# A change to a kernel

A Trainium2 kernel in raw Bass. Each change is traced through the code before it is run; then its result is given, and at the end why.

## The inputs

From the reference program:

~~~python
kernel_name = 'mk_lm_tower_d1_tok_ids1024_r4_4e2a29'
~~~

The reference program's inputs, by name, type and shape:

~~~text
x: int32 [4, 512]
L0_tok_weight: float32 [256, 50257]
L0_tok_bias: float32 [256]
L0_attn_x_r: float32 [1, 1, 256]
L0_attn_x_w: float32 [1, 1, 256]
L0_attn_x_k: float32 [1, 1, 256]
L0_attn_x_v: float32 [1, 1, 256]
L0_attn_x_a: float32 [1, 1, 256]
L0_attn_x_g: float32 [1, 1, 256]
L0_attn_w0: float32 [1, 1, 256]
L0_attn_w1: float32 [256, 64]
L0_attn_w2: float32 [64, 256]
L0_attn_a0: float32 [1, 1, 256]
L0_attn_a1: float32 [256, 64]
L0_attn_a2: float32 [64, 256]
L0_attn_v0: float32 [1, 1, 256]
L0_attn_v1: float32 [256, 32]
L0_attn_v2: float32 [32, 256]
L0_attn_g1: float32 [256, 128]
L0_attn_g2: float32 [128, 256]
L0_attn_k_k: float32 [1, 1, 256]
L0_attn_k_a: float32 [1, 1, 256]
L0_attn_r_k: float32 [4, 64]
L0_attn_Wr: float32 [256, 256]
L0_attn_Wk: float32 [256, 256]
L0_attn_Wv: float32 [256, 256]
L0_attn_Wo: float32 [256, 256]
L0_attn_ln_w: float32 [256]
L0_attn_ln_b: float32 [256]
L0_ffn_w_red: float32 [256, 16]
L0_ffn_wg: float32 [8, 16]
L0_ffn_W1: float32 [8, 256, 512]
L0_ffn_b1: float32 [8, 512]
L0_ffn_W2: float32 [8, 512, 256]
L0_ffn_b2: float32 [8, 256]
~~~

## The kernel

This version passes the check below. Parts that the changes do not touch are left out, as marked.

~~~python
import functools
from contextlib import ExitStack
import concourse.bass as bass
from concourse import mybir
F32 = mybir.dt.float32
U32 = mybir.dt.uint32
ALU = mybir.AluOpType
ACT = mybir.ActivationFunctionType
AX = mybir.AxisListType
B, T, C = 4, 512, 256
H, HS = 4, 64
L = 32
TILES = T // L
CH = 2
SLABS = TILES // CH
BLK = CH * B
NT = BLK * L
UN = CH * H
GR = 2 * H
SL = CH * L
E, HID, G = 8, 512, 16
HC = HID // 128
# ... lines 23 to 38 stand in the diff
          ("before", 128), ("tile_rows", TILES), ("tile_no", SORTED), ("slots", 128), ("row_no", TILES), ("spare_no", SORTED), ("mixes", 2 * len(MIXES)), ("headed", 2 * len(HEADED)), ("r_k_of", H),
# ... lines 40 to 47 stand in the diff
            if 0 <= turn + ahead < SLABS:
                yield step, turn + ahead
def build(nc, table, tokens, tok_bias, consts, W, w1, w2, a1, a2, v1, v2, g1, g2, w_red, wg, W1, W2, b2, kept, out):
    ctx = ExitStack()
    with ctx:
# ... lines 53 to 59 stand in the diff
            for d in dims:
                n *= d
            flat = arena[:, at[0]:at[0] + n]
            at[0] += n
            assert at[0] <= WORDS, at[0]
            if len(dims) == 1:
                return flat
            names = "abcdef"[:len(dims)]
            return flat.rearrange(f"p ({' '.join(names)}) -> p {' '.join(names)}",
                                  **{k: d for k, d in zip(names[:-1], dims[:-1])})
# ... lines 70 to 77 left out
        less_k_a, less_mean, vmean, less_least, lifted_least = carve(2), carve(CH), carve(UN), carve(1), carve(1)
        ln_w, ln_b = cst["ln_rows"][:, 0:C], cst["ln_rows"][:, C:2 * C]
        stats = carve(CH, 6)
        stats2 = carve(TILES, 6)
        moments, moments2 = carve(CH, 2), carve(TILES, 2)
        stdev, rstd = carve(CH), carve(CH)
# ... lines 84 to 86 left out
        zero_row = carve(C)
# ... lines 88 to 96 stand in the diff
        mix = [carve(2, NT) for _ in range(3)]
# ... lines 98 to 111 stand in the diff
        ysq, yn, z = carve(CH, C), carve(CH, C), carve(CH, C)
        yvar, yrs = carve(UN), carve(UN)
        zT = carve(2, NT)
# ... lines 115 to 121 stand in the diff
        ones_sb, keep_e = carve(128), carve(E * TILES)
# ... lines 123 to 128 stand in the diff
        place_e, place_f, slot_f, first_f = carve(TILES, E), carve(TILES), carve(TILES), carve(TILES)
# ... lines 130 to 141 left out
        ps = ctx.enter_context(nc.psum_tensor("ps", [128, 8, 512], F32))
# ... lines 143 to 154 left out
        def after(engine, name, n, most=None):
            if n > 0:
                engine.wait_ge(s[name], n if most is None else min(n, most))
        def quarter(b):
            return slice(L * b, L * b + L)
        def half(e):
            return slice(HS * e, HS * e + HS)
        def by_group(x):
            return x.rearrange("p (g c t) -> p g c t", g=GR, c=CH)
        def pair(x, h2):
            return x[:, h2 * NT:(h2 + 1) * NT]
        def chunk(x, h2, c):
            return x[:, h2 * NT + c * 128:h2 * NT + (c + 1) * 128]
        def flat(x):
            return x.rearrange("p a b -> p (a b)")
        def per_unit(x):
            return x.rearrange("p c (h i) -> p (c h) i", h=H)
        @block.sync
        def _(sp):
# ... lines 174 to 187 left out
            def keep(i):
                of = kept[1 + i * CH * 128:1 + (i + 1) * CH * 128, :].rearrange("(c p) (w x) -> p c w x", p=128, w=2)
                sp.wait_ge(s["slab_ok"], i + 1)
                sp.dma_start(of[:, :, 1, :], res[:, i * CH:(i + 1) * CH, :]).then_inc(s["res_kept"], 16)
                sp.wait_ge(s["xn2_ok"], i + 1)
                sp.dma_start(of[:, :, 0, :], xn2[:, i * CH:(i + 1) * CH, :]).then_inc(s["xn2_kept"], 16)
# ... lines 194 to 202 stand in the diff
                e = sp.value_load(owner[0:1, q:q + 1], min_val=0, max_val=E - 1)
                sp.dma_start(W1_s[q % WB], W1[bass.ds(e, 1)].rearrange("e p x -> (e p) x")).then_inc(s[f"w1_in{q % WB}"], 16)
            sp.wait_ge(s["owner_u"], 1)
# ... lines 206 to 208 left out
        def _(pool):
# ... lines 210 to 215 left out
                                        ).then_inc(s[f"rows_in{t // CH}" if t < 2 * CH else "rows_in"], 16)
# ... lines 217 to 223 stand in the diff
                    P.tensor_tensor(rows, rows, bias_rows.unsqueeze(1).broadcast_to([128, CH, C]), ALU.add).then_inc(s["res_ok"], 1)
                elif step == "P.lv":
                    pool.wait_ge(s["v_ok"], n)
                    P.tensor_tensor(v2nd, v, v, ALU.subtract).then_inc(s["vd_ok"], 1)
                elif step == "P.vga":
                    pool.wait_ge(s["vg_ok"], n)
                    pool.wait_ge(s["vd_ok"], n)
                    P.tensor_tensor(v2nd, v2nd, vgate, ALU.mult).then_inc(s["vs_ok"], 1)
# ... lines 232 to 241 stand in the diff
                    pool.wait_ge(s["rtv_ok"], n)
# ... lines 243 to 255 stand in the diff
                                        in_offset=bass.IndirectOffsetOnAxis(ap=rows_u[:, q:q + 1], axis=0)
# ... lines 257 to 272 left out
        def _(act):
            A = nc.scalar
            A.preload_act_table_set("natural_log_exp_and_others")
# ... lines 276 to 282 stand in the diff
                    act.wait_ge(s["sd1_ok"], n)
                    A.activation(rstd[:, 0:CH], stdev[:, 0:CH], ACT.Exp, scale=-0.5).then_inc(s["rstd1_ok"], 1)
# ... lines 285 to 289 left out
                elif step == "F.xT":
# ... lines 291 to 293 left out
                    act.wait_ge(s["xT_ps"], n)
# ... lines 295 to 300 stand in the diff
                        last = A.activation(pair(kk, h2), pair(ps[:, 1, :], h2), ACT.Identity, scale=head_of["k_k"][:, h2:h2 + 1])
# ... lines 302 to 335 left out
                elif step == "P.g":
                    act.wait_ge(s["g_ps"], n)
# ... lines 338 to 345 stand in the diff
                elif step == "P.norm":
# ... lines 347 to 352 left out
                elif step == "P.rt":
                    act.wait_ge(s["rt_ps"], n)
                    after(act, "rtv_ok", i)
# ... lines 356 to 377 stand in the diff
                elif step == "O.red":
# ... lines 379 to 382 left out
                elif step == "N.rs":
                    rows = slice(i * CH, (i + 1) * CH)
# ... lines 385 to 407 left out
                elif step == "E.fold" and i == EARLY:
                    act.wait_ge(s["wl_ps"], 1)
                    A.copy(flat(wl), ps[:, 0, 0:2 * E]).then_inc(s["wl_ok"], 1)
# ... lines 411 to 417 stand in the diff
            A.preload_act_table_set("gelu_and_others")
# ... lines 419 to 436 left out
        def _(dve):
# ... lines 438 to 448 left out
            V.memset(state, 0.0)
# ... lines 450 to 457 stand in the diff
            V.tensor_scalar(less_k_a, head_of["k_a"], -1.0, 1.0, ALU.mult, ALU.add).then_inc(s["zeroed"], 1)
# ... lines 459 to 461 left out
            def mixed(j):
                for p in range(2):
                    last = V.scalar_tensor_tensor(out=mix[j % 3][:, p, :], in0=xx[:, p].rearrange("p b t -> p (b t)"),
                                                  scalar=mixed_by[MIXES[j]][:, p:p + 1],
                                                  in1=xT[:, p, 1:CH + 1, :].rearrange("p c t -> p (c t)"),
# ... lines 467 to 473 stand in the diff
                    V.tensor_tensor(xn, res[:, i * CH:(i + 1) * CH, :], bias_rows.unsqueeze(1).broadcast_to([128, CH, C]), ALU.add).then_inc(s["biased"], 1)
# ... lines 475 to 504 left out
                elif step == "P.key":
# ... lines 506 to 509 left out
                    V.scalar_tensor_tensor(out=bn, in0=kk, scalar=-1.0, in1=iclr, op0=ALU.mult, op1=ALU.mult).then_inc(s["key_ok"], 1)
# ... lines 511 to 520 stand in the diff
                    dve.wait_ge(s["invp_ok"], n)
                    V.tensor_tensor(kP, k, invp, ALU.mult).then_inc(s["kP_ok"], 1)
                elif step == "P.bP":
                    V.tensor_tensor(bP, bn, invp, ALU.mult).then_inc(s["bP_ok"], 1)
                elif step == "P.vc":
                    dve.wait_ge(s["v2_ok"], n)
                    V.reduce_sum(vsum, per_unit(v2nd), axis=AX.X).then_inc(s["vsum_ok"], 1)
# ... lines 528 to 533 stand in the diff
                    V.tensor_tensor(n_b[par], ps[:, 2, :].rearrange("p (u x) -> p u x", u=UN), within, ALU.mult).then_inc(s["nb_ok"], 1)
# ... lines 535 to 541 left out
                elif step == "Q.X0":
                    dve.wait_ge(s["x_ps"], 4 * i + 1)
                    V.tensor_tensor(y_t, ps[:, 4, 0:UN * L].rearrange("p (u t) -> p u t", u=UN),
# ... lines 545 to 551 stand in the diff
                    dve.wait_ge(s["x_ps"], 4 * i + 2)
                    V.tensor_tensor(y_t, ps[:, 4, 0:UN * L].rearrange("p (u t) -> p u t", u=UN),
# ... lines 554 to 560 stand in the diff
                    dve.wait_ge(s["x_ps"], 4 * i + 3)
                    V.tensor_tensor(y_t, ps[:, 4, 0:UN * L].rearrange("p (u t) -> p u t", u=UN),
# ... lines 563 to 569 stand in the diff
                    dve.wait_ge(s["x_ps"], 4 * i + 4)
                    V.tensor_tensor(y_t, ps[:, 4, 0:UN * L].rearrange("p (u t) -> p u t", u=UN),
# ... lines 572 to 578 stand in the diff
                elif step == "Q.S1":
# ... lines 580 to 586 stand in the diff
                    V.reduce_sum(yvar, per_unit(ysq), axis=AX.X).then_inc(s["yvar_ok"], 1)
                elif step == "O.yn":
# ... lines 589 to 591 left out
                elif step == "O.add":
                    dve.wait_ge(s["res_ok"], n)
                    dve.wait_ge(s["o_ps"], n)
                    rows = res[:, i * CH:(i + 1) * CH, :].rearrange("p t c -> p (t c)")
                    V.tensor_tensor(rows, ps[:, 7, :], rows, ALU.add).then_inc(s["slab_ok"], 1)
# ... lines 597 to 636 left out
# ... lines 637 to 643 stand in the diff
            dve.wait_ge(s["tot_ps"], 1)
            V.tensor_tensor_scan(upto_t.rearrange("p e t -> p (e t)"), keep_e, ps[:, 4, 128:256], 0.0, ALU.mult, ALU.add).then_inc(s["route"], 1)
# ... lines 646 to 722 left out
        def _(pe):
# ... lines 724 to 742 left out
            def to_tokens(src, bank):
                for c in range(CH):
# ... lines 745 to 752 stand in the diff
                    after(pe, "lv_ok", i)
# ... lines 754 to 763 left out
                elif step == "P.r":
# ... lines 765 to 768 left out
                    headed(w_sb["r"], mix[1], 2).then_inc(s["r_ps"], 1)
                elif step == "P.v":
# ... lines 771 to 780 stand in the diff
                elif step == "P.lwa":
# ... lines 782 to 825 left out
                elif step == "P.M":
                    pe.wait_ge(s["bP_ok"], n)
                    for hp in range(2):
                        for part, (src, bank) in enumerate(((bP, 2), (kP, 3))):
                            if hp:
                                pe.wait_ge(s["m_half"], 2 * i + part + 1)
                            for c in range(CH):
                                for h in (hp, hp + 2):
# ... lines 834 to 1042 stand in the diff
                    last.then_inc(s["zT_ps"], 1)
                elif step[:3] == "R.T" and i == SLABS - 1:
# ... lines 1045 to 1071 left out
                elif step == "O.out":
# ... lines 1073 to 1079 stand in the diff
# ... lines 1080 to 1131 left out
    P = "L0_attn_"
# ... lines 1133 to 1187 left out
~~~

## The check

Each version is built for the chip and then run in the instruction-level simulator with its race detector on. The run must end, and the outputs must be finite and agree with the reference within bounds. A version can fail by a data race, a semaphore race, a deadlock, NaN or inf, wrong values, a read of memory that it has not written, or a refusal by the build. The simulator fills memory that was never written with NaN and refuses most reads of bytes that still belong to an earlier tile.

## Change 1, to the kernel above

~~~diff
--- before.py
+++ after.py
@@ -23,16 +23,25 @@
 FT = 4
 FN = FT * 128
 WB, XB = 3, 4
+DEEP = 3
 ROUTE = """scan_t more start tiles end base passed start2 place place2 place3 place_int slot_int slot base_no of_tile owner owner2 esum score spare""".split()
 SORTED = TILES + E - 1
 DECAY = -0.6065306597126334
 LIFT, LN2 = 20, 0.6931471805599453
 LN_EPS, GN_EPS, KEY_LEAST = 1e-5, 0.00064, 1e-24
-ORDER = """Q.X0:0 F.xn:2 P.norm:1 O.red:-1 R.T0:0 Q.T0:0 P.v:1 R.L0:0 Q.X1:0 P.lv:1 R.T1:0 Q.T1:0 P.lwa:1 R.L1:0 F.xT:2 O.yn:-1 N.st:-2
-Q.X2:0 P.vga:1 R.T2:0 F.xx:2 Q.T2:0 R.L2:0 P.key:1 P.wup:1 Q.W0:0 O.zT:-1 P.lg:1 N.rs:-2 Q.X3:0 R.T3:0 P.cum:1 P.vc:1 N.lm:-2 P.decay:1 N.xn:-2
-R.T6:-1 Q.T3:0 P.rt:1 R.L3:0 Q.A0:0 P.kP:1 P.ar:1 P.tokk:1 P.bP:1 Q.S0:0 R.T4:0 P.k:2 P.M:1 F.stats:3 F.rstd:3 P.q:1 O.out:-1 R.L6:-1 R.L4:0
-Q.W1:0 P.g:1 O.add:-1 R.T5:0 Q.A1:0 P.tokb:1 P.masks:1 Q.S1:0 R.L5:0 O.sq:0 P.r:2 R.T7:-2 R.L7:-2 E.norm:0 E.turn:0 E.fold:0""".split()
+PE_ORDER = """Q.X1:0 F.xT:2 Q.A0:-1 Q.T1:0 R.T4:-1 R.L2:-1 P.vga:1 Q.S0:-1 Q.X2:0 P.wup:1 P.lg:1 P.cum:1 O.out:-2 Q.W1:-1 Q.T2:0
+Q.A1:-1 P.rt:1 P.tokk:1 P.k:2 R.T0:0 Q.X3:0 Q.S1:-1 Q.T3:0 P.M:1 R.L3:-1 R.T1:0 R.T2:0 R.T5:-1 P.tokb:1 R.L0:0 P.g:1
+P.r:2 P.v:2 E.turn:0 P.norm:2 E.fold:0 R.T7:-3 R.L4:-1 Q.X0:1 R.L1:0 Q.W0:0 R.T3:0 P.lv:2 Q.T0:1 P.lwa:2 R.L5:-1
+R.T6:-1 O.zT:-1 R.L7:-3 R.L6:-2""".split()
+ACT_ORDER = """R.T2:-1 R.T5:-2 R.T7:-4 E.turn:-1 R.T6:-2 F.xn:2 E.fold:-1 Q.W0:-1 P.norm:1 P.lv:1 R.T3:-1 P.lwa:1 F.xT:2 O.zT:-2
+Q.A0:-1 P.vga:1 P.wup:1 P.lg:1 P.decay:1 Q.W1:-1 P.rt:1 Q.A1:-1 P.k:2 N.rs:-2 P.tokk:1 R.T4:-1 R.T0:0 O.sq:-1 F.rstd:3
+R.T1:0 O.red:-1 P.tokb:1 E.norm:1 N.xn:-2 P.r:2 P.g:1 P.v:2""".split()
+DVE_ORDER = """R.L6:-3 E.norm:1 Q.X1:0 Q.T1:0 F.xx:2 R.L0:-1 R.L3:-2 Q.S0:-1 P.key:1 Q.X2:0 R.L4:-2 P.vc:1 P.kP:1 O.add:-2 N.st:-2
+R.L1:-1 Q.T2:0 P.ar:1 P.k:2 P.bP:1 Q.X3:0 F.stats:3 R.L2:-1 N.lm:-2 O.red:-1 Q.S1:-1 Q.T3:0 R.L7:-3 P.masks:1 F.xn:3
+E.turn:0 O.yn:-1 P.r:2 R.L5:-2 Q.X0:1 P.v:2 Q.T0:1 P.lv:2""".split()
+POOL_ORDER = """P.vc:1 P.q:1 O.yn:-1 P.g:1 P.lv:2 F.stats:0 P.vga:2""".split()
 EARLY = 2
+ROUNDS_X, ROUNDS_T = ["Q.X0", "Q.X1", "Q.X2", "Q.X3"], ["Q.T0", "Q.T1", "Q.T2", "Q.T3"]
 MIXES = ["x_k", "x_r", "x_v", "x_w", "x_a", "x_g"]
 HEADED = ["k_k", "k_a", "a0"]
 CONSTS = [("ident", 128), ("ones_bd", 128), ("tri", B * SL), ("within", 2 * L), ("pairs", L), ("eye", L), ("low", 4 * L), ("iota", E),
@@ -40,8 +49,8 @@
           ("ln_rows", 2 * C)]
 def routed(step):
     return ROUTE.index(step) + 1
-def turns():
-    steps = [(step[:step.index(":")], int(step[step.index(":") + 1:])) for step in ORDER]
+def turns(order):
+    steps = [(step[:step.index(":")], int(step[step.index(":") + 1:])) for step in order]
     least, most = min(ahead for _, ahead in steps), max(ahead for _, ahead in steps)
     for turn in range(-most, SLABS - least):
         for step, ahead in steps:
@@ -53,7 +62,7 @@
         def sem(name):
             return ctx.enter_context(nc.semaphore(name))
         at = [0]
-        WORDS = 52000
+        WORDS = 53000
         arena = ctx.enter_context(nc.sbuf_tensor("arena", [128, WORDS], F32))
         def carve(*dims):
             n = 1
@@ -88,9 +97,10 @@
         ident = cst["ident"]
         shared = at[0]
         bias_rows = carve(C)
-        w_sb = {k: carve(2, C) for k in "rkvo"}
+        w_sb = {k: carve(2, C) for k in "rkv"}
         w1_sb, a1_sb, v1_sb, g1_sb = carve(2, 64), carve(2, 64), carve(2, 32), carve(2, 128)
         w2_sb, a2_sb, v2_sb, g2_sb = carve(C), carve(C), carve(C), carve(C)
+        w_sb["o"] = carve(2, C)
         xn = carve(CH, C)
         xT = carve(2, CH + 1, B * L)
         xx = carve(2, NT).rearrange("p a (b t) -> p a b t", b=BLK)
@@ -98,14 +108,14 @@
         low_v, low_w, low_a, low_g = carve(NT), carve(NT), carve(NT), carve(NT)
         r, k, kk, ksq, iclr, inv, t1, bn, rk = (carve(GR * SL) for _ in range(9))
         invp, kP, bP = (carve(GR * SL) for _ in range(3))
-        prod = [carve(2, B, SL + 1) for _ in range(2)]
-        ar = [carve(2, CH, B, 2 * L) for _ in range(2)]
+        prod = [carve(2, B, SL + 1) for _ in range(DEEP)]
+        ar = [carve(2, CH, B, 2 * L) for _ in range(DEEP)]
         state = carve(B, 2, HS)
         v, v2nd, vgate, sig_w, gate, rtv = (carve(CH, C) for _ in range(6))
         vsum, rt = carve(UN), carve(UN)
-        vc, gw, qg = ([carve(CH, C) for _ in range(2)] for _ in range(3))
+        vc, gw, qg = ([carve(CH, C) for _ in range(DEEP)] for _ in range(3))
         n_b, m_k = ([carve(UN, 2 * L) for _ in range(2)] for _ in range(2))
-        k_tok, b_tok = ([carve(UN, HS) for _ in range(2)] for _ in range(2))
+        k_tok, b_tok = ([carve(UN, HS) for _ in range(DEEP)] for _ in range(2))
         tu = [carve(2, UN, L) for _ in range(2)]
         y_t = carve(UN, L)
         w_s, sa = carve(C), carve(C)
@@ -115,7 +125,6 @@
         attn_end = at[0]
         xT2 = [carve(2, CH * 128) for _ in range(2)]
         W2_sb = carve(E * HC * C)
-        b2_sb = carve(E * C)
         wred_sb, wl = carve(2 * 128), carve(2, E)
         wg_sb, wgn, wgsq, wgT, wgs = carve(G), carve(G), carve(G), carve(E), carve(3)
         logits, ex, onehot = carve(TILES, E), carve(TILES, E), carve(TILES, E)
@@ -123,6 +132,7 @@
         top, topf = carve(TILES, E), carve(TILES)
         topi = carve(TILES, E).bitcast(U32)
         at[0] = shared
+        b2_sb = carve(E * C)
         esum, score = carve(TILES), carve(TILES)
         upto_t, start_t = carve(E, TILES), carve(E, TILES)
         more, tiles_e, end_e, base_e = carve(E, TILES), carve(E), carve(E), carve(E)
@@ -194,9 +204,12 @@
             keep(0)
             for e in range(E):
                 sp.dma_start(W2_sb[:, e * HC * C:(e + 1) * HC * C], W2[e]).then_inc(s["w2_in"], 16)
+            for i in range(1, SLABS - 1):
+                keep(i)
+            sp.wait_ge(s["m_ps"], SLABS)
+            sp.wait_ge(s["res_ok"], SLABS)
             sp.dma_start(b2_sb, b2[:, :]).then_inc(s["b2_in"], 16)
-            for i in range(1, SLABS):
-                keep(i)
+            keep(SLABS - 1)
             def load_w(q):
                 if q >= WB:
                     sp.wait_ge(s["pre_ok"], q - WB + 1)
@@ -217,7 +230,7 @@
             pool.wait_ge(s["consts_in"], 16)
             pool.wait_ge(s["bias_in"], 16)
             def emit(step, i):
-                n, par = i + 1, i % 2
+                n, par, deep = i + 1, i % 2, i % DEEP
                 if step == "F.stats":
                     pool.wait_ge(s["biased"], n)
                     rows = res[:, i * CH:(i + 1) * CH, :]
@@ -232,10 +245,11 @@
                     pool.wait_ge(s["vs_ok"], n)
                     P.tensor_tensor(v2nd, v2nd, v, ALU.add).then_inc(s["v2_ok"], 1)
                 elif step == "P.g":
-                    P.tensor_tensor(gw[par], gate, ln_w.unsqueeze(1).broadcast_to([128, CH, C]), ALU.mult)
+                    P.tensor_tensor(gw[deep], gate, ln_w.unsqueeze(1).broadcast_to([128, CH, C]), ALU.mult)
                 elif step == "P.vc":
                     pool.wait_ge(s["vmean_ok"], n)
-                    P.tensor_tensor(per_unit(vc[par]), per_unit(v2nd), vmean.unsqueeze(2).broadcast_to([128, UN, HS]), ALU.subtract).then_inc(s["vc_ok"], 1)
+                    after(pool, "s_ps", 2 * i - 4)
+                    P.tensor_tensor(per_unit(vc[deep]), per_unit(v2nd), vmean.unsqueeze(2).broadcast_to([128, UN, HS]), ALU.subtract).then_inc(s["vc_ok"], 1)
                 elif step == "P.q":
                     pool.wait_ge(s["rt_ok"], n)
                     P.tensor_tensor(per_unit(rtv), per_unit(v2nd), rt.unsqueeze(2).broadcast_to([128, UN, HS]), ALU.mult).then_inc(s["rtv_ok"], 1)
@@ -243,13 +257,13 @@
                     P.tensor_tensor(rtv, rtv, ln_b.unsqueeze(1).broadcast_to([128, CH, C]), ALU.add).then_inc(s["rtvb_ok"], 1)
                     pool.wait_ge(s["rtvb_ok"], n)
                     pool.wait_ge(s["g_ok"], n)
-                    P.tensor_tensor(qg[par], rtv, gate, ALU.mult)
+                    P.tensor_tensor(qg[deep], rtv, gate, ALU.mult)
                 elif step == "O.yn":
                     pool.wait_ge(s["yn_ok"], n)
-                    P.tensor_tensor(yn, yn, gw[par], ALU.mult).then_inc(s["yg_ok"], 1)
+                    P.tensor_tensor(yn, yn, gw[deep], ALU.mult).then_inc(s["yg_ok"], 1)
                     pool.wait_ge(s["yg_ok"], n)
-                    P.tensor_tensor(z, yn, qg[par], ALU.add).then_inc(s["z_ok"], 1)
-            for step, i in turns():
+                    P.tensor_tensor(z, yn, qg[deep], ALU.add).then_inc(s["z_ok"], 1)
+            for step, i in turns(POOL_ORDER):
                 emit(step, i)
             def fetch(q):
                 pool.indirect_dma_start(out=x_s[q % XB].rearrange("p w x -> p (w x)"), out_offset=None, in_=kept[:, :],
@@ -276,7 +290,7 @@
             act.wait_ge(s["zeroed"], 2)
             act.wait_ge(s["consts_in"], 16)
             def emit(step, i):
-                n, par = i + 1, i % 2
+                n, par, deep = i + 1, i % 2, i % DEEP
                 if step == "F.rstd":
                     act.wait_ge(s["mom1_ok"], n)
                     A.activation(stdev[:, 0:CH], moments[:, 0:CH, 1], ACT.Ln, bias=eps_ln).then_inc(s["sd1_ok"], 1)
@@ -295,6 +309,7 @@
                     A.copy(xT[:, :, 1:CH + 1, :], ps[:, 0, :].rearrange("p (a c t) -> p a c t", a=2, c=CH)).then_inc(s["xT_ok"], 1)
                 elif step == "P.k":
                     act.wait_ge(s["k_ps"], n)
+                    after(act, "kP_ok", i)
                     A.copy(k, ps[:, 1, :])
                     after(act, "ar_ok", i)
                     for h2 in range(2):
@@ -338,8 +353,9 @@
                     A.copy(flat(gate), ps[:, 0, :]).then_inc(s["g_ok"], 1)
                 elif step == "P.decay":
                     act.wait_ge(s["cum_ps"], n)
+                    after(act, "s_ok1", i - 2)
                     for h2 in range(2):
-                        last = A.activation(prod[par][:, h2, :, 1:SL + 1].rearrange("p b (c t) -> p c b t", c=CH),
+                        last = A.activation(prod[deep][:, h2, :, 1:SL + 1].rearrange("p b (c t) -> p c b t", c=CH),
                                             pair(ps[:, 2, :], h2).rearrange("p (c b t) -> p c b t", c=CH, b=B), ACT.Exp, scale=DECAY)
                     last
                     A.activation(invp, ps[:, 2, :], ACT.Exp, scale=-DECAY).then_inc(s["invp_ok"], 1)
@@ -356,22 +372,24 @@
                     A.copy(rt, ps[:, 1, 0:UN]).then_inc(s["rt_ok"], 1)
                 elif step == "P.tokk":
                     act.wait_ge(s["tokk_ps"], n)
-                    A.copy(flat(k_tok[par]), ps[:, 0, :]).then_inc(s["tokk_ok"], 1)
+                    after(act, "s_ps", 2 * i - 4)
+                    A.copy(flat(k_tok[deep]), ps[:, 0, :]).then_inc(s["tokk_ok"], 1)
                 elif step == "P.tokb":
                     act.wait_ge(s["tokb_ps"], n)
-                    A.copy(flat(b_tok[par]), ps[:, 1, :]).then_inc(s["tokb_ok"], 1)
+                    after(act, "s_ps", 2 * i - 4)
+                    A.copy(flat(b_tok[deep]), ps[:, 1, :]).then_inc(s["tokb_ok"], 1)
                 elif step == "Q.W0":
                     act.wait_ge(s["w_ps"], 2 * i + 1)
-                    A.copy(w_s, ps[:, 4, 0:C]).then_inc(s["w_ok"], 1)
+                    A.copy(w_s, ps[:, 6, C:2 * C]).then_inc(s["w_ok"], 1)
                 elif step == "Q.A0":
                     act.wait_ge(s["sa_ps"], 2 * i + 1)
-                    A.copy(sa, ps[:, 4, C:2 * C]).then_inc(s["sa_ok"], 1)
+                    A.copy(sa, ps[:, 6, C:2 * C]).then_inc(s["sa_ok"], 1)
                 elif step == "Q.W1":
                     act.wait_ge(s["w_ps"], 2 * i + 2)
-                    A.copy(w_s, ps[:, 4, 0:C]).then_inc(s["w_ok"], 1)
+                    A.copy(w_s, ps[:, 6, C:2 * C]).then_inc(s["w_ok"], 1)
                 elif step == "Q.A1":
                     act.wait_ge(s["sa_ps"], 2 * i + 2)
-                    A.copy(sa, ps[:, 4, C:2 * C]).then_inc(s["sa_ok"], 1)
+                    A.copy(sa, ps[:, 6, C:2 * C]).then_inc(s["sa_ok"], 1)
                 elif step == "O.sq":
                     act.wait_ge(s["y_ps"], 2 * i + 2)
                     A.activation(flat(ysq), ps[:, 5, :], ACT.Square).then_inc(s["ysq_ok"], 1)
@@ -411,7 +429,7 @@
                 elif step == "O.zT":
                     act.wait_ge(s["zT_ps"], n)
                     A.copy(flat(zT), ps[:, 7, :]).then_inc(s["zT_ok"], 1)
-            for step, i in turns():
+            for step, i in turns(ACT_ORDER):
                 emit(step, i)
             act.wait_ge(s["dif_ok"], 1)
             A.activation(ex, ex, ACT.Exp).then_inc(s["exp_ok"], 1)
@@ -450,8 +468,8 @@
             V.memset(xT, 0.0)
             V.memset(low_v[32:33, :], 1.0)
             V.memset(low_w[64:65, :], 1.0)
-            for par in range(2):
-                last = V.memset(prod[par], 1.0)
+            for deep in range(DEEP):
+                last = V.memset(prod[deep], 1.0)
             last.then_inc(s["zeroed"], 1)
             dve.wait_ge(s["zeroed"], 1)
             dve.wait_ge(s["consts_in"], 16)
@@ -467,7 +485,7 @@
                                                   op0=ALU.mult, op1=ALU.add)
                 return last
             def emit(step, i):
-                n, par = i + 1, i % 2
+                n, par, deep = i + 1, i % 2, i % DEEP
                 t_m, u_m = tu[par][:, 0], tu[par][:, 1]
                 if step == "F.stats":
                     dve.wait_ge(*((s["rows_in"], 16 * (TILES - 2 * CH)) if i > 1 else (s[f"rows_in{i}"], 16 * CH)))
@@ -511,10 +529,11 @@
                     dve.wait_ge(s["key_ok"], 3 * i + 2)
                     V.tensor_tensor(rk, r, k, ALU.mult).then_inc(s["rk_ok"], 1)
                 elif step == "P.ar":
+                    after(dve, "y_ps", 2 * i - 4)
                     for part, src in enumerate((kk, r)):
                         for h2 in range(2):
-                            upto = prod[par][:, h2, :, part:SL + part].rearrange("p b (c t) -> p c b t", c=CH)
-                            last = V.tensor_tensor(ar[par][:, h2, :, :, part * L:(part + 1) * L], pair(src, h2).rearrange("p (c b t) -> p c b t", c=CH, b=B),
+                            upto = prod[deep][:, h2, :, part:SL + part].rearrange("p b (c t) -> p c b t", c=CH)
+                            last = V.tensor_tensor(ar[deep][:, h2, :, :, part * L:(part + 1) * L], pair(src, h2).rearrange("p (c b t) -> p c b t", c=CH, b=B),
                                                    upto, ALU.mult)
                     last.then_inc(s["ar_ok"], 1)
                 elif step == "P.kP":
@@ -528,6 +547,7 @@
                     dve.wait_ge(s["vsum_ok"], n)
                     V.tensor_scalar(vmean, vsum, 1.0 / HS, None, ALU.mult).then_inc(s["vmean_ok"], 1)
                 elif step == "P.masks":
+                    after(dve, "y_ps", 2 * i - 2)
                     dve.wait_ge(s["m_ps"], n)
                     within = cst["within"].unsqueeze(1).broadcast_to([128, UN, 2 * L])
                     t_0, u_0 = tu[par][:, 0], tu[par][:, 1]
@@ -545,7 +565,7 @@
                                     cst["low"][:, 0 * L:1 * L].unsqueeze(1).broadcast_to([128, UN, L]), ALU.mult).then_inc(s["x_ok"], 1)
                 elif step == "Q.T0":
                     dve.wait_ge(s["t_ps"], 4 * i + 1)
-                    V.tensor_tensor(flat(t_m), ps[:, 6, 0:UN * L], flat(t_m), ALU.add).then_inc(s["t_ok"], 1)
+                    V.tensor_tensor(flat(t_m), ps[:, 4, C:C + UN * L], flat(t_m), ALU.add).then_inc(s["t_ok"], 1)
                     dve.wait_ge(s["t_ok"], 4 * i + 1)
                     V.transpose(flat(u_m), flat(t_m)).then_inc(s["u_ok"], 1)
                 elif step == "Q.X1":
@@ -554,7 +574,7 @@
                                     cst["low"][:, 1 * L:2 * L].unsqueeze(1).broadcast_to([128, UN, L]), ALU.mult).then_inc(s["x_ok"], 1)
                 elif step == "Q.T1":
                     dve.wait_ge(s["t_ps"], 4 * i + 2)
-                    V.tensor_tensor(flat(t_m), ps[:, 6, 0:UN * L], flat(t_m), ALU.add).then_inc(s["t_ok"], 1)
+                    V.tensor_tensor(flat(t_m), ps[:, 4, C:C + UN * L], flat(t_m), ALU.add).then_inc(s["t_ok"], 1)
                     dve.wait_ge(s["t_ok"], 4 * i + 2)
                     V.transpose(flat(u_m), flat(t_m)).then_inc(s["u_ok"], 1)
                 elif step == "Q.X2":
@@ -563,7 +583,7 @@
                                     cst["low"][:, 2 * L:3 * L].unsqueeze(1).broadcast_to([128, UN, L]), ALU.mult).then_inc(s["x_ok"], 1)
                 elif step == "Q.T2":
                     dve.wait_ge(s["t_ps"], 4 * i + 3)
-                    V.tensor_tensor(flat(t_m), ps[:, 6, 0:UN * L], flat(t_m), ALU.add).then_inc(s["t_ok"], 1)
+                    V.tensor_tensor(flat(t_m), ps[:, 4, C:C + UN * L], flat(t_m), ALU.add).then_inc(s["t_ok"], 1)
                     dve.wait_ge(s["t_ok"], 4 * i + 3)
                     V.transpose(flat(u_m), flat(t_m)).then_inc(s["u_ok"], 1)
                 elif step == "Q.X3":
@@ -572,7 +592,7 @@
                                     cst["low"][:, 3 * L:4 * L].unsqueeze(1).broadcast_to([128, UN, L]), ALU.mult).then_inc(s["x_ok"], 1)
                 elif step == "Q.T3":
                     dve.wait_ge(s["t_ps"], 4 * i + 4)
-                    V.tensor_tensor(flat(t_m), ps[:, 6, 0:UN * L], flat(t_m), ALU.add).then_inc(s["t_ok"], 1)
+                    V.tensor_tensor(flat(t_m), ps[:, 4, C:C + UN * L], flat(t_m), ALU.add).then_inc(s["t_ok"], 1)
                 elif step == "Q.S0":
                     dve.wait_ge(s["s_ps"], 2 * i + 1)
                     V.tensor_tensor(state_by, ps_state, state_by, ALU.add).then_inc(s["s_ok0"], 1)
@@ -580,7 +600,7 @@
                     dve.wait_ge(s["s_ps"], 2 * i + 2)
                     V.tensor_tensor(state_by, ps_state, state_by, ALU.add).then_inc(s["s_sum"], 1)
                     dve.wait_ge(s["s_sum"], n)
-                    whole = prod[par][:, :, :, SL:SL + 1].rearrange("p h b x -> p b h x").broadcast_to([128, B, 2, HS])
+                    whole = prod[deep][:, :, :, SL:SL + 1].rearrange("p h b x -> p b h x").broadcast_to([128, B, 2, HS])
                     V.tensor_tensor(state, state, whole, ALU.mult).then_inc(s["s_ok1"], 1)
                 elif step == "O.red":
                     dve.wait_ge(s["ysq_ok"], n)
@@ -637,7 +657,7 @@
                 elif step == "E.turn" and i == EARLY:
                     dve.wait_ge(s["wginv_ok"], 1)
                     V.tensor_scalar(wgn[0:E, :], wg_sb[0:E, :], wgs[0:E, 2:3], None, ALU.mult).then_inc(s["wgn_ok"], 1)
-            for step, i in turns():
+            for step, i in turns(DVE_ORDER):
                 emit(step, i)
             V.tensor_tensor(ex, logits, top[:, :, 0:1].broadcast_to([128, TILES, E]), ALU.subtract).then_inc(s["dif_ok"], 1)
             dve.wait_ge(s["ffn_set"], 2)
@@ -745,8 +765,29 @@
                     for h2 in range(2):
                         last = nc.tensor.transpose(ps[:, bank, c * C + h2 * 128:c * C + (h2 + 1) * 128], chunk(src, h2, c), ident)
                 return last
+            def from_values(i, c, bank, at, part, first):
+                for h in range(H):
+                    for b in range(B):
+                        q = quarter(b)
+                        mul(ps[q, bank, at + h * HS:at + (h + 1) * HS], m_k[i % 2][q, c * H + h, part:part + L], vc[i % DEEP][q, c, half(h)],
+                            start=first and h == 0, stop=False)
+            def from_state(i, c, parity, bank, at, part, ends):
+                for h in (parity, parity + 2):
+                    for b in range(B):
+                        last = mul(ps[quarter(b), bank, at + h * HS:at + (h + 1) * HS], ar[i % DEEP][half(parity), h // 2, c, b, part:part + L],
+                                   state[half(parity), b, h // 2, :], start=False, stop=ends)
+                return last
+            def to_state(i, c, batches, first):
+                for rows, values in ((k_tok[i % DEEP], vc[i % DEEP][:, c, :]), (b_tok[i % DEEP], sa)):
+                    for h in range(H):
+                        for b in batches:
+                            q = quarter(b)
+                            at = b // 2 * 128 + h // 2 * HS
+                            last = mul(ps[half(h % 2), 6 + b % 2, at:at + HS], rows[q, c * H + h, :], values[q, half(h)],
+                                       start=first and values is not sa and h < 2, stop=values is sa)
+                return last
             def emit(step, i):
-                n, par = i + 1, i % 2
+                n, par, deep = i + 1, i % 2, i % DEEP
                 t_m, u_m = tu[par][:, 0], tu[par][:, 1]
                 if step == "F.xT":
                     pe.wait_ge(s["xn_ok"], n)
@@ -771,10 +812,12 @@
                     if i == 0:
                         pe.wait_ge(s["weights_in"], 16 * 10)
                     pe.wait_ge(s["mix_ok"], 6 * i + 3)
+                    after(pe, "u_ok", 4 * i - 3)
                     by_token(w_sb["v"], mix[2], 3).then_inc(s["v_ps"], 1)
                 elif step == "P.lv":
                     if i == EARLY + 2:
                         pe.wait_ge(s["wl_ok"], 1)
+                    after(pe, "g_ok", i)
                     for kt in range(2):
                         last = mul(ps[0:32, 0, 0:NT], v1_sb[:, kt, :], mix[2][:, kt, :], start=kt == 0, stop=kt == 1)
                     last.then_inc(s["lv_ps"], 1)
@@ -834,209 +877,66 @@
                                     for b in range(B):
                                         u = c * H + h
                                         last = mul(ps[quarter(b), bank, u * 2 * L:(u + 1) * 2 * L], chunk(src, h // 2, c)[half(hp), quarter(b)],
-                                                   ar[par][half(hp), h // 2, c, b, :], start=True, stop=True)
+                                                   ar[deep][half(hp), h // 2, c, b, :], start=True, stop=True)
                             if not hp:
                                 last.then_inc(s["m_half"], 1)
                     last.then_inc(s["m_ps"], 1)
-                elif step == "Q.X0":
-                    pe.wait_ge(s["u_ok"], 4 * i + 1)
+                elif step in ROUNDS_X:
+                    pe.wait_ge(s["u_ok"], 4 * i + ROUNDS_X.index(step) + 1)
                     for u in range(UN):
                         for b in range(B):
                             q = quarter(b)
                             last = mul(ps[q, 4, u * L:(u + 1) * L], n_b[par][q, u, 0:L], u_m[q, u, :], start=True, stop=True)
                     last.then_inc(s["x_ps"], 1)
-                elif step == "Q.T0":
-                    pe.wait_ge(s["x_ok"], 4 * i + 1)
+                elif step in ROUNDS_T:
+                    pe.wait_ge(s["x_ok"], 4 * i + ROUNDS_T.index(step) + 1)
                     for u in range(UN):
                         for b in range(B):
                             q = quarter(b)
-                            last = mul(ps[q, 6, u * L:(u + 1) * L], y_t[q, u, :], t_m[q, u, :], start=True, stop=True)
+                            last = mul(ps[q, 4, C + u * L:C + (u + 1) * L], y_t[q, u, :], t_m[q, u, :], start=True, stop=True)
                     last.then_inc(s["t_ps"], 1)
-                elif step == "Q.X1":
-                    pe.wait_ge(s["u_ok"], 4 * i + 2)
-                    for u in range(UN):
-                        for b in range(B):
-                            q = quarter(b)
-                            last = mul(ps[q, 4, u * L:(u + 1) * L], n_b[par][q, u, 0:L], u_m[q, u, :], start=True, stop=True)
-                    last.then_inc(s["x_ps"], 1)
-                elif step == "Q.T1":
-                    pe.wait_ge(s["x_ok"], 4 * i + 2)
-                    for u in range(UN):
-                        for b in range(B):
-                            q = quarter(b)
-                            last = mul(ps[q, 6, u * L:(u + 1) * L], y_t[q, u, :], t_m[q, u, :], start=True, stop=True)
-                    last.then_inc(s["t_ps"], 1)
-                elif step == "Q.X2":
-                    pe.wait_ge(s["u_ok"], 4 * i + 3)
-                    for u in range(UN):
-                        for b in range(B):
-                            q = quarter(b)
-                            last = mul(ps[q, 4, u * L:(u + 1) * L], n_b[par][q, u, 0:L], u_m[q, u, :], start=True, stop=True)
-                    last.then_inc(s["x_ps"], 1)
-                elif step == "Q.T2":
-                    pe.wait_ge(s["x_ok"], 4 * i + 3)
-                    for u in range(UN):
-                        for b in range(B):
-                            q = quarter(b)
-                            last = mul(ps[q, 6, u * L:(u + 1) * L], y_t[q, u, :], t_m[q, u, :], start=True, stop=True)
-                    last.then_inc(s["t_ps"], 1)
-                elif step == "Q.X3":
-                    pe.wait_ge(s["u_ok"], 4 * i + 4)
-                    pe.wait_ge(s["w_ok"], 2 * i + 1)
-                    for u in range(UN):
-                        for b in range(B):
-                            q = quarter(b)
-                            last = mul(ps[q, 4, u * L:(u + 1) * L], n_b[par][q, u, 0:L], u_m[q, u, :], start=True, stop=True)
-                    last.then_inc(s["x_ps"], 1)
-                elif step == "Q.T3":
-                    pe.wait_ge(s["x_ok"], 4 * i + 4)
-                    for u in range(UN):
-                        for b in range(B):
-                            q = quarter(b)
-                            last = mul(ps[q, 6, u * L:(u + 1) * L], y_t[q, u, :], t_m[q, u, :], start=True, stop=True)
-                    last.then_inc(s["t_ps"], 1)
-                elif step == "Q.W0":
-                    pe.wait_ge(s["vc_ok"], n)
-                    for part, bank, at in ((0, 4, 0), (L, 5, 0 * C)):
-                        for h in range(H):
-                            for b in range(B):
-                                q, u = quarter(b), 0 * H + h
-                                mul(ps[q, bank, at + h * HS:at + (h + 1) * HS], m_k[par][q, u, part:part + L], vc[par][q, 0, half(h)],
-                                    start=h == 0 and (part == 0 or 0 == 0), stop=False)
-                    for h in (0, 2):
-                        for b in range(B):
-                            last = mul(ps[quarter(b), 4, half(h)], ar[par][half(0), h // 2, 0, b, 0:L], state[half(0), b, h // 2, :], start=False, stop=True)
-                    last.then_inc(s["w_half"], 1)
-                    for h in (0, 2):
-                        for b in range(B):
-                            last = mul(ps[quarter(b), 5, 0 * C + h * HS:0 * C + (h + 1) * HS], ar[par][half(0), h // 2, 0, b, L:2 * L], state[half(0), b, h // 2, :], start=False, stop=False)
-                    last.then_inc(s["w_half"], 1)
-                    pe.wait_ge(s["w_half"], 4 * i + 1)
-                    for h in (1, 3):
-                        for b in range(B):
-                            last = mul(ps[quarter(b), 4, half(h)], ar[par][half(1), h // 2, 0, b, 0:L], state[half(1), b, h // 2, :], start=False, stop=True)
-                    last.then_inc(s["w_ps"], 1)
-                    pe.wait_ge(s["w_half"], 4 * i + 2)
-                    for h in (1, 3):
-                        for b in range(B):
-                            last = mul(ps[quarter(b), 5, 0 * C + h * HS:0 * C + (h + 1) * HS], ar[par][half(1), h // 2, 0, b, L:2 * L], state[half(1), b, h // 2, :], start=False, stop=False)
-                    last
-                elif step == "Q.A0":
+                elif step in ("Q.W0", "Q.W1"):
+                    c = int(step[3])
+                    if c == 0:
+                        pe.wait_ge(s["vc_ok"], n)
+                        after(pe, "yn_ok", i)
+                    from_values(i, c, 5, c * C, L, c == 0)
+                    if c == 0:
+                        after(pe, "s_ok1", i)
+                    else:
+                        pe.wait_ge(s["s_ok0"], n)
+                    from_values(i, c, 6, C, 0, True)
+                    from_state(i, c, 0, 6, C, 0, True).then_inc(s["w_half"], 1)
+                    from_state(i, c, 0, 5, c * C, L, False).then_inc(s["w_half"], 1)
+                    pe.wait_ge(s["w_half"], 4 * i + 2 * c + 1)
+                    from_state(i, c, 1, 6, C, 0, True).then_inc(s["w_ps"], 1)
+                    pe.wait_ge(s["w_half"], 4 * i + 2 * c + 2)
+                    from_state(i, c, 1, 5, c * C, L, False)
+                elif step in ("Q.A0", "Q.A1"):
+                    c = int(step[3])
                     pe.wait_ge(s["t_ok"], 4 * i + 4)
+                    pe.wait_ge(s["w_ok"], 2 * i + c + 1)
                     for h in range(H):
                         for b in range(B):
                             q = quarter(b)
-                            last = mul(ps[q, 4, C + h * HS:C + (h + 1) * HS], t_m[q, 0 * H + h, :], w_s[q, half(h)], start=True, stop=True)
+                            last = mul(ps[q, 6, C + h * HS:C + (h + 1) * HS], t_m[q, c * H + h, :], w_s[q, half(h)], start=True, stop=True)
                     last.then_inc(s["sa_ps"], 1)
-                    after(pe, "zT_ok", i)
-                    for h in range(H):
-                        for b in (0, 1):
-                            q = quarter(b)
-                            last = mul(ps[half(h % 2), 6 + b % 2, b // 2 * 128 + h // 2 * HS:b // 2 * 128 + (h // 2 + 1) * HS], k_tok[par][q, 0 * H + h, :],
-                                       vc[par][q, 0, half(h)], start=h < 2, stop=False)
-                elif step == "Q.S0":
-                    pe.wait_ge(s["sa_ok"], 2 * i + 1)
-                    for h in range(H):
-                        for b in (0, 1):
-                            q = quarter(b)
-                            last = mul(ps[half(h % 2), 6 + b % 2, b // 2 * 128 + h // 2 * HS:b // 2 * 128 + (h // 2 + 1) * HS], b_tok[par][q, 0 * H + h, :],
-                                       sa[q, half(h)], start=False, stop=True)
-                    last.then_inc(s["s_half"], 1)
-                    for h in range(H // 2):
-                        for b in range(B):
-                            q = quarter(b)
-                            last = mul(ps[q, 5, 0 * C + h * HS:0 * C + (h + 1) * HS], n_b[par][q, 0 * H + h, L:2 * L], sa[q, half(h)],
-                                       start=False, stop=True)
-                    pe.wait_ge(s["s_half"], 2 * i + 1)
-                    for h in range(H):
-                        for b in (2, 3):
-                            q = quarter(b)
-                            last = mul(ps[half(h % 2), 6 + b % 2, b // 2 * 128 + h // 2 * HS:b // 2 * 128 + (h // 2 + 1) * HS], k_tok[par][q, 0 * H + h, :],
-                                       vc[par][q, 0, half(h)], start=False, stop=False)
-                    for h in range(H):
-                        for b in (2, 3):
-                            q = quarter(b)
-                            last = mul(ps[half(h % 2), 6 + b % 2, b // 2 * 128 + h // 2 * HS:b // 2 * 128 + (h // 2 + 1) * HS], b_tok[par][q, 0 * H + h, :],
-                                       sa[q, half(h)], start=False, stop=True)
-                    last.then_inc(s["s_ps"], 1)
-                    for h in range(H // 2, H):
-                        for b in range(B):
-                            q = quarter(b)
-                            last = mul(ps[q, 5, 0 * C + h * HS:0 * C + (h + 1) * HS], n_b[par][q, 0 * H + h, L:2 * L], sa[q, half(h)],
-                                       start=False, stop=True)
-                    last.then_inc(s["y_ps"], 1)
-                elif step == "Q.W1":
-                    for part, bank, at in ((0, 4, 0), (L, 5, 1 * C)):
-                        for h in range(H):
-                            for b in range(B):
-                                q, u = quarter(b), 1 * H + h
-                                mul(ps[q, bank, at + h * HS:at + (h + 1) * HS], m_k[par][q, u, part:part + L], vc[par][q, 1, half(h)],
-                                    start=h == 0 and (part == 0 or 1 == 0), stop=False)
-                    pe.wait_ge(s["s_ok0"], n)
-                    for h in (0, 2):
-                        for b in range(B):
-                            last = mul(ps[quarter(b), 4, half(h)], ar[par][half(0), h // 2, 1, b, 0:L], state[half(0), b, h // 2, :], start=False, stop=True)
-                    last.then_inc(s["w_half"], 1)
-                    for h in (0, 2):
-                        for b in range(B):
-                            last = mul(ps[quarter(b), 5, 1 * C + h * HS:1 * C + (h + 1) * HS], ar[par][half(0), h // 2, 1, b, L:2 * L], state[half(0), b, h // 2, :], start=False, stop=False)
-                    last.then_inc(s["w_half"], 1)
-                    pe.wait_ge(s["w_half"], 4 * i + 3)
-                    for h in (1, 3):
-                        for b in range(B):
-                            last = mul(ps[quarter(b), 4, half(h)], ar[par][half(1), h // 2, 1, b, 0:L], state[half(1), b, h // 2, :], start=False, stop=True)
-                    last.then_inc(s["w_ps"], 1)
-                    pe.wait_ge(s["w_half"], 4 * i + 4)
-                    for h in (1, 3):
-                        for b in range(B):
-                            last = mul(ps[quarter(b), 5, 1 * C + h * HS:1 * C + (h + 1) * HS], ar[par][half(1), h // 2, 1, b, L:2 * L], state[half(1), b, h // 2, :], start=False, stop=False)
-                    last
-                elif step == "Q.A1":
-                    pe.wait_ge(s["w_ok"], 2 * i + 2)
+                elif step in ("Q.S0", "Q.S1"):
+                    c = int(step[3])
+                    after(pe, "zT_ok" if c == 0 else "slab_ok", i)
+                    pe.wait_ge(s["sa_ok"], 2 * i + c + 1)
+                    to_state(i, c, (0, 1), True).then_inc(s["s_half"], 1)
                     for h in range(H):
                         for b in range(B):
                             q = quarter(b)
-                            last = mul(ps[q, 4, C + h * HS:C + (h + 1) * HS], t_m[q, 1 * H + h, :], w_s[q, half(h)], start=True, stop=True)
-                    last.then_inc(s["sa_ps"], 1)
-                    after(pe, "slab_ok", i)
-                    for h in range(H):
-                        for b in (0, 1):
-                            q = quarter(b)
-                            last = mul(ps[half(h % 2), 6 + b % 2, b // 2 * 128 + h // 2 * HS:b // 2 * 128 + (h // 2 + 1) * HS], k_tok[par][q, 1 * H + h, :],
-                                       vc[par][q, 1, half(h)], start=h < 2, stop=False)
-                elif step == "Q.S1":
-                    pe.wait_ge(s["sa_ok"], 2 * i + 2)
-                    for h in range(H):
-                        for b in (0, 1):
-                            q = quarter(b)
-                            last = mul(ps[half(h % 2), 6 + b % 2, b // 2 * 128 + h // 2 * HS:b // 2 * 128 + (h // 2 + 1) * HS], b_tok[par][q, 1 * H + h, :],
-                                       sa[q, half(h)], start=False, stop=True)
-                    last.then_inc(s["s_half"], 1)
-                    for h in range(H // 2):
-                        for b in range(B):
-                            q = quarter(b)
-                            last = mul(ps[q, 5, 1 * C + h * HS:1 * C + (h + 1) * HS], n_b[par][q, 1 * H + h, L:2 * L], sa[q, half(h)],
-                                       start=False, stop=True)
-                    pe.wait_ge(s["s_half"], 2 * i + 2)
-                    for h in range(H):
-                        for b in (2, 3):
-                            q = quarter(b)
-                            last = mul(ps[half(h % 2), 6 + b % 2, b // 2 * 128 + h // 2 * HS:b // 2 * 128 + (h // 2 + 1) * HS], k_tok[par][q, 1 * H + h, :],
-                                       vc[par][q, 1, half(h)], start=False, stop=False)
-                    for h in range(H):
-                        for b in (2, 3):
-                            q = quarter(b)
-                            last = mul(ps[half(h % 2), 6 + b % 2, b // 2 * 128 + h // 2 * HS:b // 2 * 128 + (h // 2 + 1) * HS], b_tok[par][q, 1 * H + h, :],
-                                       sa[q, half(h)], start=False, stop=True)
-                    last.then_inc(s["s_ps"], 1)
-                    for h in range(H // 2, H):
-                        for b in range(B):
-                            q = quarter(b)
-                            last = mul(ps[q, 5, 1 * C + h * HS:1 * C + (h + 1) * HS], n_b[par][q, 1 * H + h, L:2 * L], sa[q, half(h)],
+                            last = mul(ps[q, 5, c * C + h * HS:c * C + (h + 1) * HS], n_b[par][q, c * H + h, L:2 * L], sa[q, half(h)],
                                        start=False, stop=True)
                     last.then_inc(s["y_ps"], 1)
+                    pe.wait_ge(s["s_half"], 2 * i + c + 1)
+                    to_state(i, c, (2, 3), False).then_inc(s["s_ps"], 1)
                 elif step == "O.zT":
                     pe.wait_ge(s["z_ok"], n)
+                    pe.wait_ge(s["s_ok1"], n)
                     for p in range(2):
                         for c in range(CH):
                             last = nc.tensor.transpose(ps[:, 7, p * NT + c * 128:p * NT + (c + 1) * 128], z[:, c, p * 128:(p + 1) * 128], ident)
@@ -1073,7 +973,7 @@
                     after(pe, "s_ok0", i + 2, 1 * SLABS)
                     pe.wait_ge(s["zT_ok"], n)
                     by_token(w_sb["o"], zT, 7).then_inc(s["o_ps"], 1)
-            for step, i in turns():
+            for step, i in turns(PE_ORDER):
                 emit(step, i)
             mm = nc.tensor.matmul
             pe.wait_ge(s["onehot_ok"], SLABS)
~~~

### Trace

1. The diff, in order.
   - One `ORDER` becomes four lists, and `turns(order)` reads each one. `DEEP = 3` is added and `WORDS` goes to 53000.
   - `w_sb["o"]` moves behind `g2_sb`.
   - `prod`, `ar`, `vc`, `gw`, `qg`, `k_tok` and `b_tok` get three slots.
   - `b2_sb` moves to `shared`, and its DMA waits `m_ps` and `res_ok`.
   - Pool, ACT and DVE gain `after` waits.
   - w and sa move to bank 6 columns C:2C, and T moves to bank 4 columns C:2C.
   - The PE Q steps are folded into helpers. `O.zT` waits `s_ok1`. `P.v` and `P.lv` gain waits.

2. Space. The third slots add `prod` 520, `ar` 1024, `vc/gw/qg` 1536 and `k_tok/b_tok` 1024, which is 4104 words. `b2_sb` takes 2048 words out of the part above `attn_end`. The arena is 53000*4 = 212000 bytes, against about 208 KiB usable in the Trainium skill's SBUF page, that is about 212,800. It fits by about 800 bytes. The total of all carves cannot be formed, because carve lines are left out.

3. Does `b2_sb` overwrite live weights? From `shared`: `bias_rows` 256, r/k/v 1536 (1792), `w1_sb` 128 (1920), `a1_sb` 128 (2048). `b2_sb` is 8*256 = 2048 words, so it ends exactly where `v1_sb` starts. `w_sb["o"]`, which `O.out` reads late, is outside.
   - PE readers: `P.k`, `P.r`, `P.v` and `P.lwa` of slab 7 precede `P.M` of slab 7 in `PE_ORDER`, and the DMA waits `m_ps` 8.
   - `bias_rows` readers: the DVE add feeds `biased`, and the Pool add feeds `res_ok` 8.
   Both are covered. `keep(7)` queued behind these waits blocks neither `P.M` nor the Pool add.

4. Three-slot reuse, slab i against i-3.
   - `k_tok`, `b_tok`, `vc`: `after(..., "s_ps", 2 * i - 4)`. For i=3 the value is 2, so S0 and S1 of slab 0 are done.
   - `ar`: `y_ps` 2i-4; for i=3 that is 2, after slab 0's last `from_state`.
   - `prod`: `s_ok1` i-2; for i=3 that is 1, after DVE used `whole` of slab 0.
   - `gw`, `qg`: written and read by Pool; `O.yn:-1` and `P.g:1` are two slabs apart, under three, and Pool waits its own `yg_ok` (in `O.yn`) and `vs_ok` (in `P.vga`) between the old read and the new write.
   - `n_b`, `m_k`, `tu` stay at two slots: `P.masks` waits `y_ps` 2i-2; for i=2 that is 2, past slab 0.

5. Bank 4. X writes 0:256 and T writes 256:512. T waits `x_ok`, so DVE has finished reading X. X1 to X3 wait `u_ok`, which follows DVE's T read. T3 gives no `u_ok`; X0 of slab i+1 waits `u_ok` 4(i+1)+1 from `P.masks`, which follows `Q.T3` in `DVE_ORDER`. Closed.

6. Bank 6, shared by w, sa and state. W0 writes bank 6 after `s_ok1` i, and W1 after `s_ok0` i+1, so DVE has read the state sums. A waits `w_ok`, S waits `sa_ok`. Does a `start=True` clear an open group? `to_state` opens and closes inside one S step. For batches 2,3 it uses `start=False` on columns 128:256, whose bits the first part cleared. W's group closes before A starts. Nothing is cut.

7. Row tiles in one bank. The PSUM page of the Trainium skill reports collisions between different row tiles of one tiling mode. Batches 0 and 2 share bank 6, and `s_half` 2i+c+1 stands between them. The state parities are separated by `w_half` 4i+2c+1 and +2. Values followed by state change from a 32-row to a 64-row tile, and bank 6 now has no bank-5 work between them. The same pair of tiles met in the old W0 with no semaphore. The printed rule covers one mode only, so this leaves a small doubt.

8. Bank 5. W0 waits `yn_ok` i, so slab i-1's y was read. W0's `start` clears the whole bank; W1 uses `start=False` on the other half. `y_ps` now comes before batches 2,3, but its waiters guard `ar`, `n_b` and bank 5 only. Those last matmuls read `k_tok`, `b_tok`, `vc` and `sa`, which `s_ps` guards, or for `sa` the later `sa_ps`.

9. Bank 7. zT(i) waits `s_ok1` i+1. S0(i+1) waits `zT_ok` i+1. Out(i) waits `s_ok0` i+2, capped at 8. S1(i+1) waits `slab_ok` i+1. `PE_ORDER` gives S0(k), out(k-1), S1(k), and DVE gives S0, `O.add`, S1. No overlap and no cycle.

10. Is `gate` overwritten early? ACT `P.g` shows only `g_ps`. Pool `P.g` of slab m precedes Pool `P.vga` of m+1, whose `v2_ok` DVE `P.vc` needs. DVE then does `bP`, PE `P.M` waits `bP_ok`, and PE `P.g` of m+1 follows. Pool reads are finished first.

11. Other single buffers. `k`: ACT waits `kP_ok`. `kP`: `P.masks` waited `m_ps`, and tokk precedes M. `bP`: PE tokb precedes the next X1, whose `x_ps` DVE waits on before the next bP. `invp`: cum of the next slab follows M, which waited bP. `w_s` and `sa`: PE runs A0, S0, W1, A1, S1, W0, so each copy follows its last reader.

12. Cycles, middle turn k. PE P.k comes after out(k-1), T2(k) and rt(k+1). ACT P.k(k+2) needs kP and ar of k+1. DVE reaches ar after X2, O.add and T2, all issued by PE earlier. PE W0(k) needs yn(k-1). DVE reaches it after T3 and masks(k+1), and M precedes W0. ACT O.sq(k-1) needs S1(k-1), also earlier. zT(k-1) at the end of PE's turn needs z from Pool's same turn, which no PE step after it feeds. Start: PE and Pool begin at turn -2, ACT and DVE at -3, with F.stats and F.rstd first. `P.lv` of slab 4 waits `wl_ok`; PE issues E.fold(2) just before it. ACT's E.fold is at the top of turn 3, behind nothing from PE's later steps that is visible.

13. Banks 0 to 3. v(i) waits `u_ok` 4i-3, which is masks(i-1), for bank 3. lv(i) waits `g_ok` i for bank 0. xT(i) waits `lv_ok` i. The PE waits for norm, tokb and the R steps are in lines left out, so they stay unproved.

14. Weighing. Every reuse traced above is ordered by waits, its own or a chain of others, and no cycle was found. The riskiest new access is the DMA of `b2_sb` over the attention weights, closed by `sp.wait_ge(s["m_ps"], SLABS)` and the `res_ok` wait. The remaining risk is an order-dependent race in left-out steps. The forecast is a pass.

Verdict before the run: it passes the check (chance of passing: 73 in 100).

### Result

The version passed the check. It also gave the right result on a Trainium2 chip.

## Why change 1 passed

A near version failed with a data race:

~~~text
RaceCondition: Single-core race (core 0)
WRITE(arena) without proper synchronization with prior op READ(arena) which is DVE instruction #56, but this WRITE is only synchronized with DVE instructions through #53.
Prior Instruction I-1783 : DVE TensorTensor wait:S[invp_ok]>=1 out=[dt.float32@arena_set+19601:[[53000, 128], [1, 512]]] in=[dt.float32@arena_set+14993:[[53000, 128], [1, 512]], dt.float32@arena_set+19089:[[53000, 128], [1, 512]]] op=AluOpType.mult  update:S[kP_ok]++1
Current Instruction I-935 : ACT TensorCopy wait:S[k_ps]>=2 out=[dt.float32@arena_set+14993:[[53000, 128], [1, 512]]] in=[dt.float32@ps_set+512:[[4096, 128], [1, 512]]] 
~~~

From that version to this one (the hunks that bear on the fault; 5 others are left out):

~~~diff
--- before.py
+++ after.py
@@ -30,13 +30,15 @@
 LIFT, LN2 = 20, 0.6931471805599453
 LN_EPS, GN_EPS, KEY_LEAST = 1e-5, 0.00064, 1e-24
-ORDER = """Q.X0:0 F.xn:2 P.norm:1 P.v:1
-Q.T0:0 Q.W0:-1 P.lv:1 O.zT:-2 P.lwa:1
-Q.X1:0 Q.A0:-1 F.xT:2 P.vga:1 F.xx:2
-Q.T1:0 Q.S0:-1 P.key:1 P.wup:1 P.lg:1 O.out:-2
-Q.X2:0 Q.W1:-1 P.cum:1 P.vc:1 P.decay:1 P.rt:1 O.add:-2
-Q.T2:0 Q.A1:-1 P.kP:1 P.ar:1 P.k:2 N.st:-2 N.rs:-2 N.lm:-2 N.xn:-2
-Q.X3:0 Q.S1:-1 O.sq:-1 P.tokk:1 P.bP:1 P.q:1 F.stats:3 F.rstd:3 E.norm:0
-Q.T3:0 O.red:-1 P.M:1 P.g:1 O.yn:-1 P.masks:1 P.tokb:1 E.turn:0 E.fold:0 P.r:2
-R.T0:0 R.L0:0 R.T1:0 R.L1:0 R.T2:0 R.L2:0 R.T3:0 R.L3:0 R.T4:-1 R.L4:-1 R.T5:-1 R.L5:-1 R.T6:-2 R.L6:-2 R.T7:-2 R.L7:-2""".split()
+PE_ORDER = """Q.X1:0 F.xT:2 Q.A0:-1 Q.T1:0 R.T4:-1 R.L2:-1 P.vga:1 Q.S0:-1 Q.X2:0 P.wup:1 P.lg:1 P.cum:1 O.out:-2 Q.W1:-1 Q.T2:0
+Q.A1:-1 P.rt:1 P.tokk:1 P.k:2 R.T0:0 Q.X3:0 Q.S1:-1 Q.T3:0 P.M:1 R.L3:-1 R.T1:0 R.T2:0 R.T5:-1 P.tokb:1 R.L0:0 P.g:1
+P.r:2 P.v:2 E.turn:0 P.norm:2 E.fold:0 R.T7:-3 R.L4:-1 Q.X0:1 R.L1:0 Q.W0:0 R.T3:0 P.lv:2 Q.T0:1 P.lwa:2 R.L5:-1
+R.T6:-1 O.zT:-1 R.L7:-3 R.L6:-2""".split()
+ACT_ORDER = """R.T2:-1 R.T5:-2 R.T7:-4 E.turn:-1 R.T6:-2 F.xn:2 E.fold:-1 Q.W0:-1 P.norm:1 P.lv:1 R.T3:-1 P.lwa:1 F.xT:2 O.zT:-2
+Q.A0:-1 P.vga:1 P.wup:1 P.lg:1 P.decay:1 Q.W1:-1 P.rt:1 Q.A1:-1 P.k:2 N.rs:-2 P.tokk:1 R.T4:-1 R.T0:0 O.sq:-1 F.rstd:3
+R.T1:0 O.red:-1 P.tokb:1 E.norm:1 N.xn:-2 P.r:2 P.g:1 P.v:2""".split()
+DVE_ORDER = """R.L6:-3 E.norm:1 Q.X1:0 Q.T1:0 F.xx:2 R.L0:-1 R.L3:-2 Q.S0:-1 P.key:1 Q.X2:0 R.L4:-2 P.vc:1 P.kP:1 O.add:-2 N.st:-2
+R.L1:-1 Q.T2:0 P.ar:1 P.k:2 P.bP:1 Q.X3:0 F.stats:3 R.L2:-1 N.lm:-2 O.red:-1 Q.S1:-1 Q.T3:0 R.L7:-3 P.masks:1 F.xn:3
+E.turn:0 O.yn:-1 P.r:2 R.L5:-2 Q.X0:1 P.v:2 Q.T0:1 P.lv:2""".split()
+POOL_ORDER = """P.vc:1 P.q:1 O.yn:-1 P.g:1 P.lv:2 F.stats:0 P.vga:2""".split()
 EARLY = 2
 ROUNDS_X, ROUNDS_T = ["Q.X0", "Q.X1", "Q.X2", "Q.X3"], ["Q.T0", "Q.T1", "Q.T2", "Q.T3"]
@@ -308,4 +310,5 @@
                 elif step == "P.k":
                     act.wait_ge(s["k_ps"], n)
+                    after(act, "kP_ok", i)
                     A.copy(k, ps[:, 1, :])
                     after(act, "ar_ok", i)
~~~

The easiest place to break is `k`, which has one slot. ACT's `A.copy(k, ps[:, 1, :])` for slab i overwrites what DVE's `V.tensor_tensor(kP, k, invp, ALU.mult)` reads for slab i-1. The copy waits `k_ps`, which by itself does not name that read. `after(act, "ar_ok", i)` stands behind the copy, so it protects `kk`, not `k`.

The message shows this pair. I-1783 reads `k` at 14993 and raises `kP_ok`. I-935 writes 14993 with only `S[k_ps]>=2`, so it is slab 1 against slab 0. DVE was ordered through #53, while the read is #56.

The near version's single list put `P.k:2` before `P.tokk:1`, and ACT had no wait for kP. This version adds `after(act, "kP_ok", i)` before the copy: for slab 1 it needs `kP_ok` 1, which is the blamed read's own increment. The rule comes from the message: the write must be synchronized with that read.

`PE_ORDER` also puts `P.tokk:1` directly before `P.k:2`. As tokk consumes `kP`, `k_ps` likely implies kP there too, and likewise in the kernel before the change, where `P.tokk:1` also preceded `P.k:2`. The tokk wait is left out, and this order without the new line is not run. The printed wait suffices alone: `P.kP:1` precedes ACT's need, and `rk`, the other printed DVE reader of `k`, precedes kP.

The trace in hindsight. Step 11 closed the real risk in one clause, "`k`: ACT waits `kP_ok`", without testing the count; step 14 instead ranked the `b2_sb` DMA as riskiest. False in step 12: "PE P.k comes after out(k-1)"; with `O.out:-2` beside `Q.T2:0` it is out(k-2). Also there, "PE issues E.fold(2) just before it": six listed steps stand between `E.fold:0` and `P.lv:2`. And "ACT's E.fold is at the top of turn 3": six listed steps precede it. In step 8, "its waiters guard `ar`, `n_b` and bank 5 only" is too narrow: the `y_ps` wait in `P.masks` also guards `m_k` and `tu`, as step 4 says, and the matmuls moved behind `y_ps` read neither. None changes the outcome. Step 13 rested on left-out waits for norm, tokb and the R steps, and step 2 on carves it could not sum; for this version the simulator result settles the first and the build the second. The row-tile doubt of step 7 is not settled by the simulator; the reported chip run gave the right result.

To carry over. When one issue order is split per engine or resequenced, check each single-slot buffer's overwrite for a wait or an explicit drain, placed before the write itself, that implies its last reader on each engine in the previous slab complete; the wait may be on that reader's increment, for a compute reader on a later compute increment of its engine, or through a chain of waits as for `gate` in step 10; a wait placed after the first of two writes covers only the second.
